# Start-up rework: the first adjacency strips loaded and masked on GpSimd, x loads split between Sync and Scalar queues, square-sum scratch moved from PSUM to SBUF, and the TensorE products and left-term spread reordered

A Trainium2 kernel in raw Bass, reviewed for correctness before it was run.

## The reference

~~~python
import numpy as np
import jax
import jax.numpy as jnp
def _softmax(x, axis=-1):
    return jax.nn.softmax(x, axis=axis)
def _gelu(x):
    return jax.nn.gelu(x, approximate=True)
def _silu(x):
    return jax.nn.silu(x)
def _sigmoid(x):
    return jax.nn.sigmoid(x)
def _layernorm(x, axis=-1, eps=1e-5):
    m = jnp.mean(x, axis=axis, keepdims=True)
    v = jnp.var(x, axis=axis, keepdims=True)
    return (x - m) / jnp.sqrt(v + eps)
def _scatter_add(tgt, idx, src, axis=0):
    return tgt.at[idx].add(src)
def _segment_sum(src, seg, n):
    return jax.ops.segment_sum(src, seg, n)
kernel_name = 'mk_adj_resnorm_d1_adj_256_247aac'
def setup_inputs(seed: int = 0):
    np.random.seed(seed)
    _w = jnp.asarray
    def _rec_inputs():
        import jax
        import jax.numpy as jnp
        _gk = jax.random.key(seed)
        x = -0.0005207 + 1.001 * jax.random.normal(jax.random.fold_in(_gk, 1), (8192, 256), jnp.float32)
        _w = (1.0 + jnp.arange(8192, dtype=jnp.float32)) ** -0.5
        _w = _w / _w.mean()
        _pij = jnp.clip(0.00390625 * _w[:, None] * _w[None, :], 0.0, 1.0)
        _a = jax.random.uniform(jax.random.fold_in(_gk, 2), (8192, 8192)) < _pij
        _af = _a.astype(jnp.float32)
        adj = _af
        return x, adj
    x, adj = _rec_inputs()
    def _L0_gnn_setup():
        import jax, jax.numpy as jnp
        import numpy as np
        N = 8192
        IN_DIM = 512
        HID = 256
        REL_DIM = 256
        key = jax.random.key(seed)
        ks = jax.random.split(key, 8)
        s = 1.0 / np.sqrt(IN_DIM)
        return {'relation': jax.random.normal(ks[0], (N, REL_DIM), dtype=jnp.float32), 'context': jax.random.normal(ks[1], (N, IN_DIM), dtype=jnp.float32), 'adj_tensor': jax.random.randint(ks[2], (N, N), 0, 2).astype(jnp.float32), 'W_common': jax.random.normal(ks[3], (HID, IN_DIM), dtype=jnp.float32) * s, 'w_left': jax.random.normal(ks[4], (HID,), dtype=jnp.float32) * (1.0 / np.sqrt(HID)), 'b_left': jax.random.normal(ks[5], (), dtype=jnp.float32) * 0.01, 'w_right': jax.random.normal(ks[6], (HID,), dtype=jnp.float32) * (1.0 / np.sqrt(HID)), 'b_right': jax.random.normal(ks[7], (), dtype=jnp.float32) * 0.01}
    _L0_gnn_all = _L0_gnn_setup()
    _L0_gnn_in = {k: v for k, v in _L0_gnn_all.items() if k in ('context', 'W_common', 'w_left', 'b_left', 'w_right', 'b_right', )}
    del _L0_gnn_all
    return {
        "x": x,
        "adj": adj,
        "L0_gnn_context": _L0_gnn_in["context"],
        "L0_gnn_W_common": _L0_gnn_in["W_common"],
        "L0_gnn_w_left": _L0_gnn_in["w_left"],
        "L0_gnn_b_left": _L0_gnn_in["b_left"],
        "L0_gnn_w_right": _L0_gnn_in["w_right"],
        "L0_gnn_b_right": _L0_gnn_in["b_right"],
    }
def reference(x, adj, L0_gnn_context, L0_gnn_W_common, L0_gnn_w_left, L0_gnn_b_left, L0_gnn_w_right, L0_gnn_b_right):
    import jax
    import jax.numpy as jnp
    def _L0_gnn_ref(relation, context, adj_tensor, W_common, w_left, b_left, w_right, b_right):
        import jax, jax.numpy as jnp
        import numpy as np
        N = 8192
        IN_DIM = 512
        HID = 256
        REL_DIM = 256
        in_fts = context @ W_common.T
        left = in_fts @ w_left + b_left
        right = in_fts @ w_right + b_right
        logits = left[:, None] + right[None, :]
        logits = jnp.where(logits >= 0, logits, 0.2 * logits)
        logits = jnp.where(adj_tensor <= 0.0, -jnp.inf, logits)
        coefs = jax.nn.softmax(logits, axis=-1)
        x = coefs @ relation
        return jax.nn.relu(x)
    x = _layernorm(x + _L0_gnn_ref(x, L0_gnn_context, adj, L0_gnn_W_common, L0_gnn_w_left, L0_gnn_b_left, L0_gnn_w_right, L0_gnn_b_right), axis=-1)
    return x
_drawn_inputs = setup_inputs
def setup_inputs(seed=0):
    import zlib
    import numpy as np
    out = dict(_drawn_inputs(seed))
    spreads = {}
    factors = {}
    for name, (base, spread) in spreads.items():
        noise = np.random.default_rng([zlib.crc32(name.encode()), seed]).standard_normal(out[name].shape)
        drawn = base * np.exp(spread * noise) if base else spread * noise
        out[name] = jnp.asarray(drawn.astype(out[name].dtype))
    for name, factor in factors.items():
        out[name] = (out[name] * factor).astype(out[name].dtype)
    return out
~~~

## The kernel before

This version passed the check below.

~~~python
import math
import concourse.bass as bass
from concourse import mybir
from contextlib import ExitStack
F32 = mybir.dt.float32
F16 = mybir.dt.float16
I32 = mybir.dt.int32
ALU = mybir.AluOpType
ACT = mybir.ActivationFunctionType
AX = mybir.AxisListType
def build(nc, x, adj, ctx_in, w_common, w_left, b_left, w_right, b_right, out):
    N, D = x.shape
    CIN = ctx_in.shape[1]
    HID = w_common.shape[0]
    P = 128
    Q = 4
    B = P // Q
    NQ = N // Q
    JB = NQ // B
    NS = N // B
    SG = P // B
    NG = N // P
    XW = D + 2
    NB = 4
    NY = 4
    CT = 8
    NCH = JB // CT
    XCH = [(0, 16), (16, 32), (32, 48), (48, 56), (56, 64)]
    NX = len(XCH)
    SW = 4
    LB = 4
    NLB = NG // LB
    LW = LB * SG
    NPL = 12
    NHI = 2
    HB = JB // 2
    WSCALE = 2.0 ** 10
    FSCALE = 2.0 ** 14
    PSCALE = 2.0 ** 15
    KEEP = 2.0 ** 126
    BIG = 2.0 ** 100
    SPREAD = 10.0
    SLOPE = 0.2
    EPS = 1e-5
    FLOOR = -1e28
    GEN = 19
    stack = ExitStack()
    with stack:
        def sb(name, shape, dt=F32):
            return stack.enter_context(nc.sbuf_tensor(name, shape, dt))
        def sem(name):
            return stack.enter_context(nc.semaphore(name))
        X = sb("X", [P, JB, XW])
        T = sb("T", [P, 2, JB, P])
        xs2 = sb("xs2", [P, HB, D])
        strip = sb("strip", [P, NB, NQ])
        gw = sb("gw", [P, NQ])
        arow = sb("arow", [P, NS])
        ident = sb("ident", [P, P])
        ones = sb("ones", [B, P])
        R = sb("R", [P, Q, B])
        r = sb("r", [P, JB])
        E = sb("E", [P, JB + LW])
        Et = sb("Et", [P, JB + LW])
        word = sb("word", [P, JB + LW])
        L = sb("L", [P, LB, SG])
        F = sb("F", [P, JB])
        Fx = sb("Fx", [P, JB])
        SS = sb("SS", [P, JB // SW])
        rT = sb("rT", [P, JB])
        wcol = sb("wcol", [P, 2, HID // P])
        bias = sb("bias", [P, 2])
        small = sb("small", [P, 80])
        y = xs2[:, 0:NY, :]
        xrow = xs2[:, NY:NY + 2, :]
        junk_row = xs2[:, NY + 2, :]
        lctx01 = gw[:, :].rearrange("p (g k) -> p g k", k=CIN)
        lctx = xs2[:, 8:16, :].rearrange("p j d -> p (j d)").rearrange("p (g k) -> p g k", k=CIN)
        ljunk = xs2[:, 16:20, :].rearrange("p j d -> p (j d)").rearrange("p (b k) -> p b k", k=CIN)
        Xflat = X[:, :, :].rearrange("p j w -> p (j w)")
        X16 = Xflat.bitcast(F16).rearrange("p (j w) -> p j w", w=2 * XW)
        T16 = T[:, :, :, :].rearrange("p b j m -> p (b j m)").bitcast(F16).rearrange(
            "p (b j m e) -> p b j m e", b=2, j=JB, e=2)
        word16 = word[:, :].bitcast(F16).rearrange("p (j e) -> p j e", e=2)
        Thalf = [T[:, o, :, :].rearrange("p j m -> p (j m)") for o in range(2)]
        CW = CT * CIN
        ctx_home = [Thalf[1][:, 0:CW], Thalf[1][:, CW:2 * CW], Thalf[0][:, 0:CW], Thalf[0][:, CW:2 * CW]]
        ctx_home += [Xflat[:, c * CW:(c + 1) * CW] for c in range(4)]
        cstage = [home.rearrange("p (t k) -> p t k", k=CIN) for home in ctx_home]
        xs1 = Thalf[1].rearrange("p (j d) -> p j d", d=D)
        W = strip[:, 3, 0:2 * CIN].rearrange("p (h k) -> p h k", h=2)
        wrep = strip[:, 3, 2 * CIN:2 * CIN + 4 * P].rearrange("p (c h m) -> p c h m", c=2, h=2)
        def xrows(j, n=1):
            half = xs2 if j < HB else xs1
            rows = half[:, j % HB:j % HB + n, :]
            return rows if n > 1 else rows.rearrange("p j d -> p (j d)")
        order = list(range(JB - 1, -1, -1))
        when = {j: i for i, j in enumerate(order)}
        mx2, ssx = small[:, 0:2], small[:, 2:3]
        amx = small[:, 4:7]
        cap, flag, zero, warm = (small[:, c:c + 1] for c in range(8, 12))
        pe2, sc = small[:, 14:15], small[:, 15:16]
        half = small[:, 16:17].bitcast(I32)
        power = small[:, 17:18]
        mnq, m1, mn, nmax, c4 = small[:, 18:19], small[:, 19:20], small[:, 20:21], small[:, 21:22], small[:, 22:26]
        nb1, nb2 = small[:, 26:27], small[:, 27:28]
        mxc, diag = small[0:3, 28:29], small[0:3, 29:32]
        c1, c2, bsum = small[:, 64:65], small[:, 65:66], small[:, 74:75]
        l4, S4 = small[:, 66:70], small[:, 70:74]
        lw = slice(JB, JB + LW)
        def st(c, o):
            return small[:, 32 + 8 * o + c:33 + 8 * o + c]
        psum2 = stack.enter_context(nc.psum_tensor("ps", [P, 2, 512], F32))
        ps = [psum2[:, i, :] for i in range(2)]
        square_junk = psum2[:, :, :].rearrange("p b k -> p (b k)")
        pt = stack.enter_context(nc.psum_tensor("pt", [P, 512], F32))
        vl = stack.enter_context(nc.psum_tensor("vl", [P, CIN], F32))
        tab = stack.enter_context(nc.psum_tensor("tab", [P, NQ], F32))
        gw16 = gw[:, :].bitcast(F16)
        s_id = sem("identity_ready")
        s_one = sem("ones_ready")
        s_w = sem("weights_in")
        s_wc = sem("weight_vectors_in")
        s_b = sem("biases_in")
        s_ctx = [sem(f"context_in{s}") for s in range(NCH)]
        s_lc = sem("group_context_in")
        s_const = sem("selectors_ready")
        s_ld = sem("left_dots_done")
        s_lm = sem("left_by_strip_ready")
        s_lb = sem("left_on_all_quadrants")
        s_la = sem("left_read")
        s_lx = sem("left_exponent_ready")
        s_le = sem("left_exponentials_ready")
        s_lw = sem("left_word_steps")
        s_x = [sem(f"x_in{c}") for c in range(NX)]
        s_wrep = sem("w_replicated")
        s_v = sem("v_ready")
        s_dot = sem("dots_done")
        s_lr = sem("right_ready")
        s_stat = sem("r_extremes_by_partition")
        s_bc = sem("maxima_transposed")
        s_dg = sem("maxima_on_diagonal")
        s_all = sem("maxima_on_all_partitions")
        s_amx = sem("maxima_copied")
        s_set = sem("vector_setup_steps")
        s_arg = sem("exponents_ready")
        s_exp = sem("exponentials_ready")
        s_word = sem("word_steps")
        s_gt = sem("general_table_steps")
        s_tab = sem("tables_ready")
        s_ss = sem("x_square_sums")
        s_sc = sem("x_scale_steps")
        s_Fx = sem("x_factors_ready")
        s_xh = sem("x_high_ready")
        s_xl = sem("x_low_ready")
        s_xf = sem("x_scaled_in_place")
        s_xp = sem("x_low_ready_by_pool")
        s_one_col = sem("ones_column_steps")
        s_adj = [sem(f"adj_in{b}") for b in range(NB)]
        s_adjp = [sem(f"adj_by_pool_in{b}") for b in range(NB)]
        s_xq = [sem(f"x_by_pool_in{c}") for c in range(NX)]
        s_m = sem("mask_or_exponentials_ready")
        s_p = sem("words_masked")
        s_t = sem("words_transposed")
        s_mm = sem("products_done")
        s_z = sem("general_exponents_ready")
        s_gen = sem("general_steps")
        s_pack = sem("general_pack_steps")
        s_wrel = sem("general_first_exponential")
        s_xr = [sem(f"xrow_in{o}") for o in range(2)]
        s_rd = sem("reciprocal_ready")
        s_y = sem("quotient_ready")
        s_res = sem("residual_ready")
        s_nm = sem("mean_ready")
        s_var = sem("variance_ready")
        s_ve = sem("variance_eps_ready")
        s_rstd = sem("rstd_ready")
        s_nmr = sem("shift_ready")
        s_out = sem("rows_normalised")
        s_store = [sem(f"rows_stored{o}") for o in range(NY)]
        block = stack.enter_context(nc.Block())
        def strip_quarter(queue, n, q, done=None):
            queue.dma_start(strip[q * B:(q + 1) * B, n % NB, :],
                            adj[n * B:(n + 1) * B, q * NQ:(q + 1) * NQ]).then_inc(done or s_adj[n % NB], 16)
        def x_quarter(queue, c, q, done):
            j0, j1 = XCH[c]
            queue.dma_start(xrows(j0, j1 - j0)[q * B:(q + 1) * B, :, :],
                            x[q * NQ + j0 * B:q * NQ + j1 * B, :].rearrange("(j p) d -> p j d", p=B)).then_inc(done, 16)
        @block.sync
        def _(sp):
            def load_strip(n):
                for q in (0, 2, 1, 3):
                    strip_quarter(sp, n, q)
            def store(g):
                sp.wait_ge(s_out, g + 1)
                sp.dma_start(out[g * P:(g + 1) * P, :], y[:, g % NY, :]).then_inc(s_store[g % NY], 16)
            def load_xrow(g):
                if g >= 2:
                    sp.wait_ge(s_res, g - 1)
                sp.dma_start(xrow[:, g % 2, :], x[g * P:(g + 1) * P, :]).then_inc(s_xr[g % 2], 16)
            def load_left_rows(b):
                rows = ctx_in[b * LB * P:(b + 1) * LB * P, :].rearrange("(g p) k -> p g k", p=P)
                sp.dma_start(lctx01 if b < 2 else lctx, rows).then_inc(s_lc, 16)
            def load_context(c):
                sp.dma_start(cstage[c], ctx_in.rearrange("(p j) k -> p j k", p=P)[:, c * CT:(c + 1) * CT, :]).then_inc(
                    s_ctx[c], 16)
            sp.dma_start(W, w_common.rearrange("(p h) k -> p h k", p=P)).then_inc(s_w, 16)
            for c, v in enumerate((w_right, w_left)):
                sp.dma_start(wcol[:, c, :], v.rearrange("(p h) -> p h", p=P)).then_inc(s_wc, 16)
            for c in range(2):
                load_context(c)
            load_left_rows(0)
            for c in range(2, NCH):
                load_context(c)
            for c, v in enumerate((b_right, b_left)):
                sp.dma_start(bias[:, c:c + 1], v.broadcast_to([P, 1])).then_inc(s_b, 16)
            sp.wait_ge(s_v, 2)
            for n in range(NB):
                for q in (0, 1):
                    strip_quarter(sp, n, q)
            sp.wait_ge(s_dot, 2 * CT)
            for c in range(NX):
                for q in (0, 1):
                    x_quarter(sp, c, q, s_x[c])
            sp.wait_ge(s_ld, LB)
            load_left_rows(1)
            for n in range(NS):
                g, k = divmod(n, SG)
                if n + NB < NS:
                    sp.wait_ge(s_t, n + 1)
                    load_strip(n + NB)
                if n == 2 * NB - 1:
                    sp.wait_ge(s_xl, JB - NPL)
                    sp.wait_ge(s_xp, NPL)
                    for h in range(2):
                        load_xrow(h)
                if n % LW == 12 and n // LW + 2 < NLB:
                    b = n // LW + 2
                    sp.wait_ge(s_ld, LB * b)
                    load_left_rows(b)
                if k == 2 and g >= 2:
                    load_xrow(g)
                if k == 2 and g >= 3:
                    store(g - 3)
            for g in range(NG - 3, NG):
                store(g)
            for o in range(NY):
                sp.wait_ge(s_store[o], 16 * (NG // NY))
        @block.gpsimd
        def _(pool):
            nc.gpsimd.memset(ident[:, :], 0.0).then_inc(s_id, 1)
            nc.gpsimd.memset(ones[:, :], 1.0).then_inc(s_one, 1)
            nc.gpsimd.memset(power, -0.5).then_inc(s_one, 1)
            nc.gpsimd.memset(zero, 0.0).then_inc(s_one, 1)
            pool.wait_ge(s_id, 1)
            nc.gpsimd.affine_select(out=ident[:, :], in_=ident[:, :], compare_op=ALU.not_equal, fill=1.0, base=0,
                                    pattern=[[-1, P]], channel_multiplier=1).then_inc(s_id, 1)
            pool.wait_ge(s_ctx[NCH - 2], 16)
            pool.wait_ge(s_v, 2)
            for n in range(NB):
                for q in (2, 3):
                    strip_quarter(nc.gpsimd, n, q, s_adjp[n])
            pool.wait_ge(s_dot, 2 * CT)
            for c in range(NX):
                for q in (2, 3):
                    x_quarter(nc.gpsimd, c, q, s_xq[c])
            pool.wait_ge(s_Fx, 1)
            pool.wait_ge(s_xl, JB - NPL)
            XB = 4
            for j in range(NPL - XB, -1, -XB):
                rows = xrows(j, XB)
                pool.wait_ge(s_xh, when[j] + 1)
                nc.gpsimd.tensor_tensor(rows, rows,
                                        Fx[:, j:j + XB].rearrange("p (j c) -> p j c", c=1).broadcast_to([P, XB, D]),
                                        ALU.mult).then_inc(s_xf, 1)
                pool.wait_ge(s_xf, (NPL - j) // XB)
                nc.gpsimd.tensor_tensor(X16[:, j:j + XB, D + 2:2 * D + 2], rows, X16[:, j:j + XB, 0:D],
                                        ALU.subtract).then_inc(s_xp, XB)
            pool.wait_ge(s_one, 2)
            for g in range(NG):
                o = g % NY
                pool.wait_ge(s_var, g + 1)
                nc.gpsimd.tensor_scalar(st(4, o), st(3, o), 1.0 / D, EPS, ALU.mult, ALU.add).then_inc(s_ve, 1)
                pool.wait_ge(s_ve, g + 1)
                nc.gpsimd.tensor_tensor(st(5, o), st(4, o), power, ALU.pow).then_inc(s_rstd, 1)
                pool.wait_ge(s_rstd, g + 1)
                nc.gpsimd.tensor_tensor(st(6, o), st(2, o), st(5, o), ALU.mult).then_inc(s_nmr, 1)
        @block.tensor
        def _(pe):
            pe.wait_ge(s_w, 16)
            pe.wait_ge(s_wrep, 1)
            for c, v in enumerate((ps[0], vl)):
                for h in range(2):
                    m = nc.tensor.matmul(v[:, 0:CIN], wrep[:, c, h, :], W[:, h, :], start=(h == 0), stop=(h == 1))
                m.then_inc(s_v, 1)
            def spread_left(b):
                pe.wait_ge(s_lm, b + 1)
                if b >= 2:
                    pe.wait_ge(s_la, b - 1)
                nc.tensor.matmul(pt[:, 0:LW], R[:, :, :].rearrange("p q i -> p (q i)"),
                                 L[:, :, :].rearrange("p g s -> p (g s)"), start=True, stop=True).then_inc(s_lb, 1)
            pe.wait_ge(s_const, 3)
            spread_left(0)
            pe.wait_ge(s_id, 2)
            pe.wait_ge(s_one, 2)
            pe.wait_ge(s_stat, 2)
            nc.tensor.transpose(pt[0:2, P:2 * P], mx2, ident[:, :]).then_inc(s_bc, 1)
            pe.wait_ge(s_dg, 1)
            nc.tensor.matmul(pt[:, 2 * P:2 * P + 2], ones[0:2, :], diag[0:2, 0:2], start=True, stop=True).then_inc(s_all, 1)
            pe.wait_ge(s_sc, 1)
            nc.tensor.transpose(pt[0:1, P:2 * P], ssx, ident[:, :]).then_inc(s_bc, 1)
            pe.wait_ge(s_dg, 2)
            nc.tensor.matmul(pt[:, 2 * P:2 * P + 1], ones[0:1, :], mxc[0:1, :], start=True, stop=True).then_inc(s_all, 1)
            pe.wait_ge(s_one_col, 2)
            for g in range(NG):
                o = g % 2
                pe.wait_ge(s_t, (g + 1) * SG)
                if g >= 2:
                    pe.wait_ge(s_y, g - 1)
                for i, jb in enumerate(order if g == 0 else range(JB)):
                    hi, lo = T16[:, o, jb, :, 1], T16[:, o, jb, :, 0]
                    if g == 0:
                        pe.wait_ge(s_xh, i + 1)
                    nc.tensor.matmul(ps[o][:, 0:D + 1], hi, X16[:, jb, 0:D + 1], start=(i == 0), stop=False)
                    nc.tensor.matmul(ps[o][:, 0:D + 1], lo, X16[:, jb, 0:D + 1], start=False, stop=False)
                    if g > 0:
                        m = nc.tensor.matmul(ps[o][:, 0:D + 1], hi, X16[:, jb, D + 2:2 * D + 3], start=False,
                                             stop=(i == JB - 1))
                if g == 0:
                    for i, jb in enumerate(order):
                        if jb < NPL:
                            pe.wait_ge(s_xp, NPL - jb)
                        else:
                            pe.wait_ge(s_xl, when[jb] + 1)
                        m = nc.tensor.matmul(ps[o][:, 0:D + 1], T16[:, o, jb, :, 1], X16[:, jb, D + 2:2 * D + 3],
                                             start=False, stop=(i == JB - 1))
                m.then_inc(s_mm, 1)
                if g % LB == 1 and g // LB + 1 < NLB:
                    spread_left(g // LB + 1)
        @block.scalar
        def _(act):
            act.wait_ge(s_one, 3)
            nc.scalar.activation(warm, zero, ACT.Exp)
            act.wait_ge(s_arg, 2)
            nc.scalar.activation(E[:, :], E[:, :], ACT.Exp, scale=1.0 - SLOPE).then_inc(s_exp, 1)
            act.wait_ge(s_arg, 3)
            nc.scalar.activation(F[:, :], F[:, :], ACT.Exp).then_inc(s_exp, 1)
            act.wait_ge(s_set, 2)
            general = act.value_load(flag.bitcast(I32)[0:1, 0:1])
            def square_sums(c):
                act.wait_ge(s_x[c], 32)
                act.wait_ge(s_xq[c], 32)
                for j in range(XCH[c][0], XCH[c][1], SW):
                    if j >= SW:
                        act.wait_ge(s_ss, j // SW)
                    nc.scalar.activation(square_junk, xrows(j, SW).rearrange("p j d -> p (j d)"), ACT.Square,
                                         accum_out=SS[:, j // SW:j // SW + 1]).then_inc(s_ss, 1)
            def high_part(j):
                act.wait_ge(s_Fx, 1)
                nc.scalar.activation(X16[:, j, 0:D], xrows(j), ACT.Copy, scale=Fx[:, j:j + 1]).then_inc(s_xh, 1)
            def left_exponentials(b):
                act.wait_ge(s_lx, b)
                nc.scalar.activation(E[:, lw], E[:, lw], ACT.Exp, scale=1.0 - SLOPE).then_inc(s_le, 1)
            def quotient(g, o, turn):
                act.wait_ge(s_rd, g + 1)
                if not isinstance(turn, int) or turn > 0:
                    act.wait_ge(s_store[o], turn * 16)
                nc.scalar.activation(y[:, o, :], ps[o % 2][:, 0:D], ACT.Relu, scale=st(0, o)).then_inc(s_y, 1)
            def variance(g, o):
                act.wait_ge(s_res, g + 1)
                nc.scalar.activation(st(2, o), st(1, o), ACT.Copy, scale=-1.0 / D).then_inc(s_nm, 1)
                act.wait_ge(s_nm, g + 1)
                if not isinstance(g, int) or g >= 1:
                    act.wait_ge(s_var, g)
                nc.scalar.activation(junk_row, y[:, o, :], ACT.Square, bias=st(2, o),
                                     accum_out=st(3, o)).then_inc(s_var, 1)
            def normalise(g, o):
                act.wait_ge(s_nmr, g + 1)
                nc.scalar.activation(y[:, o, :], y[:, o, :], ACT.Identity, scale=st(5, o),
                                     bias=st(6, o)).then_inc(s_out, 1)
            def keep(n):
                s = strip[:, n % NB, :]
                if n < NB:
                    act.wait_ge(s_adjp[n], 32)
                act.wait_ge(s_adj[n % NB], 64 * (n // NB) + 32)
                nc.scalar.activation(s, s, ACT.Relu, scale=KEEP).then_inc(s_m, 1)
            def exponentials(n, b):
                s = strip[:, b, :]
                act.wait_ge(s_z, n + 1)
                nc.scalar.activation(gw[:, :], s, ACT.Exp, bias=nb2, scale=-SLOPE * BIG).then_inc(s_wrel, 1)
                nc.scalar.activation(s, s, ACT.Exp, bias=nb1, scale=-BIG).then_inc(s_m, 1)
            def general_steps(it):
                for u in range(NY):
                    for k in range(SG):
                        late = not isinstance(it, int) or it * NY + u >= 2
                        o, turn = (u + 2) % NY, it - (1 if u < 2 else 0)
                        if late and k == 1:
                            quotient(it * NY + u - 2, o, turn)
                        if late and k == 2:
                            variance(it * NY + u - 2, o)
                        if late and k == 3:
                            normalise(it * NY + u - 2, o)
                        exponentials((it * NY + u) * SG + k, k % NB)
            with act.If(general == 0):
                for n in range(NB):
                    keep(n)
                for c in range(NX):
                    square_sums(c)
                for n in range(NB, NS):
                    g, k = divmod(n, SG)
                    if k == 3 and g >= 2:
                        quotient(g - 2, (g - 2) % NY, (g - 2) // NY)
                    if k == 0 and g >= 3:
                        variance(g - 3, (g - 3) % NY)
                    if k == 1 and g >= 3:
                        normalise(g - 3, (g - 3) % NY)
                    if n < 2 * NB:
                        for j in order[(n - NB) * 13:(n - NB + 1) * 13]:
                            high_part(j)
                    keep(n)
                    if n == 2 * NB - 1:
                        for j in order[NB * 13:JB]:
                            high_part(j)
                    if n % LW == 0:
                        left_exponentials(n // LW)
                variance(NG - 3, (NG - 3) % NY)
                normalise(NG - 3, (NG - 3) % NY)
            with act.Else():
                for c in range(NX):
                    square_sums(c)
                for j in order:
                    high_part(j)
                general_steps(0)
                general_steps(1)
                with act.Fori(2, NG // NY) as it:
                    general_steps(it)
            for g in range(NG - 2, NG):
                quotient(g, g % NY, g // NY)
                variance(g, g % NY)
                normalise(g, g % NY)
        @block.vector
        def _(dve):
            dve.wait_ge(s_wc, 32)
            for c in range(2):
                for h in range(2):
                    m = nc.vector.tensor_copy(wrep[:, c, h, :], wcol[:, c, h:h + 1].broadcast_to([P, P]))
            m.then_inc(s_wrep, 1)
            dve.wait_ge(s_id, 2)
            nc.vector.tensor_reduce(R[:, 0, :], ident[:, :].rearrange("p (q i) -> p i q", q=Q), AX.X,
                                    ALU.add).then_inc(s_const, 1)
            nc.vector.tensor_reduce(S4, ident[:, :].rearrange("p (q i) -> p q i", q=Q), AX.X, ALU.add).then_inc(s_const, 1)
            dve.wait_ge(s_const, 1)
            nc.vector.tensor_copy(R[:, 1:Q, :], R[:, 0:1, :].broadcast_to([P, Q - 1, B])).then_inc(s_const, 1)
            def left_dot(b, q, rows, junk):
                nc.vector.scalar_tensor_tensor(out=junk, in0=rows[:, q, :], scalar=1.0, in1=vl[:, :], op0=ALU.mult,
                                               op1=ALU.mult, accum_out=l4[:, q:q + 1]).then_inc(s_ld, 1)
            def left_by_strip(b):
                dve.wait_ge(s_ld, b * LB + LB)
                nc.vector.tensor_tensor(L[:, :, :], l4.rearrange("p (g c) -> p g c", c=1).broadcast_to([P, LB, SG]),
                                        S4.rearrange("p (c s) -> p c s", c=1).broadcast_to([P, LB, SG]),
                                        ALU.mult).then_inc(s_lm, 1)
            dve.wait_ge(s_v, 1)
            for c in range(NCH):
                dve.wait_ge(s_ctx[c], 16)
                for t in range(CT):
                    j = c * CT + t
                    if j >= 4:
                        dve.wait_ge(s_dot, j - 3)
                    k = j % 4
                    nc.vector.scalar_tensor_tensor(out=tab[:, k * CIN:(k + 1) * CIN], in0=cstage[c][:, t, :], scalar=1.0,
                                                   in1=ps[0][:, 0:CIN], op0=ALU.mult, op1=ALU.mult,
                                                   accum_out=r[:, j:j + 1]).then_inc(s_dot, 1)
                if c == 2:
                    dve.wait_ge(s_dot, (c + 1) * CT)
                    dve.wait_ge(s_v, 2)
                    dve.wait_ge(s_lc, 16)
                    for q in range(LB):
                        left_dot(0, q, lctx01, tab[:, q * CIN:(q + 1) * CIN])
                    dve.wait_ge(s_const, 3)
                    left_by_strip(0)
            rmax, nrmin = amx[:, 0:1], amx[:, 1:2]
            dve.wait_ge(s_b, 32)
            nc.vector.tensor_tensor(bsum, bias[:, 0:1], bias[:, 1:2], ALU.add).then_inc(s_set, 1)
            dve.wait_ge(s_dot, JB)
            nc.vector.tensor_reduce(mx2[:, 0:1], r[:, :], AX.X, ALU.max).then_inc(s_stat, 1)
            nc.vector.tensor_reduce(mx2[:, 1:2], r[:, :], AX.X, ALU.min, negate=True).then_inc(s_stat, 1)
            nc.vector.transpose(rT[:, :].rearrange("p (c h) -> p h c", h=NHI),
                                r[:, :].rearrange("p (h c) -> p h c", h=NHI)).then_inc(s_lr, 1)
            dve.wait_ge(s_bc, 1)
            nc.vector.tensor_reduce(mxc[0:2, :], pt[0:2, P:2 * P], AX.X, ALU.max).then_inc(s_amx, 1)
            dve.wait_ge(s_amx, 1)
            nc.vector.tensor_scalar(diag[0:2, 0:2], ident[0:2, 0:2], mxc[0:2, :], None, ALU.mult).then_inc(s_dg, 1)
            dve.wait_ge(s_all, 1)
            nc.vector.tensor_copy(amx[:, 0:2], pt[:, 2 * P:2 * P + 2]).then_inc(s_amx, 1)
            dve.wait_ge(s_amx, 2)
            dve.wait_ge(s_set, 1)
            nc.vector.tensor_tensor(c1, bsum, nrmin, ALU.subtract).then_inc(s_amx, 1)
            nc.vector.scalar_tensor_tensor(out=cap, in0=rmax, scalar=-1.0, in1=nrmin, op0=ALU.mult,
                                           op1=ALU.subtract).then_inc(s_amx, 1)
            nc.vector.tensor_scalar(E[:, 0:JB], r[:, :], nrmin, -1.0, ALU.add, ALU.mult).then_inc(s_arg, 1)
            dve.wait_ge(s_amx, 4)
            dve.wait_ge(s_lb, 1)
            nc.vector.tensor_scalar(E[:, lw], pt[:, 0:LW], c1, 0.0, ALU.add, ALU.min).then_inc(s_amx, 1)
            dve.wait_ge(s_amx, 5)
            nc.vector.tensor_scalar(E[:, lw], E[:, lw], cap, None, ALU.max).then_inc(s_arg, 1)
            dve.wait_ge(s_lr, 1)
            nc.vector.tensor_scalar(F[:, :], rT[:, :], rmax, None, ALU.subtract).then_inc(s_arg, 1)
            nc.vector.tensor_scalar(flag.bitcast(I32), cap, -SPREAD, None, ALU.is_lt).then_inc(s_set, 1)
            nc.vector.tensor_tensor(c2, bsum, rmax, ALU.add).then_inc(s_amx, 1)
            dve.wait_ge(s_exp, 1)
            nc.vector.tensor_scalar(Et[:, :].bitcast(I32), E[:, :].bitcast(I32), -8192, None,
                                    ALU.bitwise_and).then_inc(s_word, 1)
            dve.wait_ge(s_word, 1)
            nc.vector.tensor_tensor(E[:, :], E[:, :], Et[:, :], ALU.subtract).then_inc(s_word, 1)
            nc.vector.tensor_scalar(word16[:, :, 1], Et[:, :], WSCALE, None, ALU.mult).then_inc(s_word, 1)
            dve.wait_ge(s_word, 2)
            nc.vector.tensor_scalar(word16[:, :, 0], E[:, :], WSCALE, None, ALU.mult).then_inc(s_word, 1)
            dve.wait_ge(s_word, 4)
            def table():
                nc.vector.transpose(tab[:, :].rearrange("p (c j) -> p j c", c=B),
                                    word[:, 0:JB].rearrange("p (j c) -> p j c", c=1).broadcast_to([P, JB, B])).then_inc(
                    s_tab, 1)
            table()
            nc.vector.tensor_copy(arow[:, 0:LW], word[:, lw]).then_inc(s_tab, 1)
            dve.wait_ge(s_tab, 2)
            dve.wait_ge(s_set, 2)
            dve.wait_ge(s_exp, 2)
            general = dve.value_load(flag.bitcast(I32)[0:1, 0:1])
            def one_columns():
                nc.vector.tensor_scalar(X16[:, :, D], F[:, :], FSCALE, None, ALU.mult).then_inc(s_one_col, 1)
                dve.wait_ge(s_one_col, 1)
                nc.vector.scalar_tensor_tensor(out=X16[:, :, 2 * D + 2], in0=F[:, :], scalar=FSCALE, in1=X16[:, :, D],
                                               op0=ALU.mult, op1=ALU.subtract).then_inc(s_one_col, 1)
            def second_left_dots():
                dve.wait_ge(s_lc, 32)
                for q in range(LB):
                    left_dot(1, q, lctx01, Xflat[:, q % 2 * CIN:(q % 2 + 1) * CIN])
                    if q < LB - 1:
                        dve.wait_ge(s_ld, LB + q)
                left_by_strip(1)
            def x_factors():
                dve.wait_ge(s_ss, JB // SW)
                nc.vector.tensor_reduce(ssx, SS[:, :], AX.X, ALU.max).then_inc(s_sc, 1)
                dve.wait_ge(s_bc, 2)
                nc.vector.tensor_reduce(mxc[0:1, :], pt[0:1, P:2 * P], AX.X, ALU.max).then_inc(s_dg, 1)
                dve.wait_ge(s_all, 2)
                nc.vector.tensor_scalar(half, pt[:, 2 * P:2 * P + 1].bitcast(I32), 24, None,
                                        ALU.logical_shift_right).then_inc(s_sc, 1)
                dve.wait_ge(s_sc, 2)
                nc.vector.tensor_scalar(pe2.bitcast(I32), half, 64, None, ALU.add).then_inc(s_sc, 1)
                nc.vector.tensor_scalar(sc.bitcast(I32), half, -1, 204, ALU.mult, ALU.add).then_inc(s_sc, 1)
                dve.wait_ge(s_sc, 3)
                nc.vector.tensor_scalar(pe2.bitcast(I32), pe2.bitcast(I32), 23, None,
                                        ALU.logical_shift_left).then_inc(s_sc, 1)
                dve.wait_ge(s_sc, 4)
                nc.vector.tensor_scalar(sc.bitcast(I32), sc.bitcast(I32), 23, None,
                                        ALU.logical_shift_left).then_inc(s_sc, 1)
                dve.wait_ge(s_sc, 6)
                nc.vector.tensor_scalar(Fx[:, :], F[:, :], sc, None, ALU.mult).then_inc(s_Fx, 1)
            def low_part(j):
                dve.wait_ge(s_xh, when[j] + 1)
                nc.vector.scalar_tensor_tensor(out=X16[:, j, D + 2:2 * D + 2], in0=xrows(j), scalar=Fx[:, j:j + 1],
                                               in1=X16[:, j, 0:D], op0=ALU.mult, op1=ALU.subtract).then_inc(s_xl, 1)
            def general_tables():
                nc.vector.memset(F[:, :], 1.0).then_inc(s_gt, 1)
                nc.vector.tensor_scalar(word[:, 0:JB], r[:, :], rmax, -1.0 / BIG, ALU.subtract, ALU.mult).then_inc(s_gt, 1)
                dve.wait_ge(s_amx, 6)
                nc.vector.tensor_scalar(arow[:, 0:LW], pt[:, 0:LW], c2, None, ALU.add).then_inc(s_gt, 1)
                dve.wait_ge(s_gt, 3)
                table()
                dve.wait_ge(s_tab, 3)
            def left_step(b, k, fast=True):
                if not fast and isinstance(b, int) and b == 1 and k <= 11:
                    return
                if 7 <= k < 7 + LB:
                    q = k - 7
                    if q == 0:
                        dve.wait_ge(s_lc, (b + 1) * 16)
                    dve.wait_ge(s_ld, b * LB + q - 1)
                    left_dot(b, q, lctx01 if isinstance(b, int) and b == 1 else lctx, ljunk[:, q % 2, :])
                if k == 11:
                    left_by_strip(b)
                if k == 13:
                    dve.wait_ge(s_lb, b + 1)
                    if fast:
                        nc.vector.tensor_scalar(E[:, lw], pt[:, 0:LW], c1, 0.0, ALU.add, ALU.min).then_inc(s_la, 1)
                        dve.wait_ge(s_la, b)
                        nc.vector.tensor_scalar(E[:, lw], E[:, lw], cap, None, ALU.max).then_inc(s_lx, 1)
                    else:
                        a = arow[:, b * LW:(b + 1) * LW] if isinstance(b, int) else arow[:, bass.ds(b * LW, LW)]
                        nc.vector.tensor_scalar(a, pt[:, 0:LW], c2, None, ALU.add).then_inc(s_la, 1)
                if k == 14 and fast:
                    dve.wait_ge(s_le, b)
                    nc.vector.tensor_scalar(Et[:, lw].bitcast(I32), E[:, lw].bitcast(I32), -8192, None,
                                            ALU.bitwise_and).then_inc(s_lw, 1)
                    dve.wait_ge(s_lw, b * 4 - 3)
                    nc.vector.tensor_tensor(E[:, lw], E[:, lw], Et[:, lw], ALU.subtract).then_inc(s_lw, 1)
                    a16 = arow[:, b * LW:(b + 1) * LW].bitcast(F16).rearrange("p (j e) -> p j e", e=2)
                    nc.vector.tensor_scalar(a16[:, :, 1], Et[:, lw], WSCALE, None, ALU.mult).then_inc(s_lw, 1)
                    dve.wait_ge(s_lw, b * 4 - 2)
                    nc.vector.tensor_scalar(a16[:, :, 0], E[:, lw], WSCALE, None, ALU.mult).then_inc(s_lw, 1)
                if k == 15:
                    if fast:
                        dve.wait_ge(s_lw, b * 4)
                    else:
                        dve.wait_ge(s_la, b)
            def masked(n):
                s = strip[:, n % NB, :]
                dve.wait_ge(s_m, n + 1)
                nc.vector.scalar_tensor_tensor(out=s, in0=tab[:, :], scalar=arow[:, n:n + 1], in1=s, op0=ALU.max,
                                               op1=ALU.min).then_inc(s_p, 1)
            def general_weights(n, b, use):
                s = strip[:, b, :]
                s16 = s.bitcast(F16).rearrange("p (c e) -> p c e", e=2)
                hi = gw16[:, 0:NQ]
                an = arow[:, n:n + 1] if isinstance(n, int) else arow[:, bass.ds(n, 1)]
                step = [0]
                def chain(m):
                    m.then_inc(s_gen, 1)
                    step[0] += 1
                    dve.wait_ge(s_gen, n * GEN + step[0])
                if isinstance(n, int) and n < NB:
                    dve.wait_ge(s_adjp[n], 32)
                dve.wait_ge(s_adj[b], use * 64 - 32)
                chain(nc.vector.scalar_tensor_tensor(out=s, in0=s, scalar=0.0, in1=tab[:, :], op0=ALU.is_le,
                                                     op1=ALU.max))
                chain(nc.vector.tensor_reduce(mnq, s, AX.X, ALU.min))
                for q in range(Q):
                    chain(nc.vector.tensor_copy(c4[0:B, q:q + 1], mnq[q * B:(q + 1) * B, :]))
                chain(nc.vector.tensor_reduce(m1[0:B, :], c4[0:B, :], AX.X, ALU.min))
                for q in range(Q):
                    chain(nc.vector.tensor_copy(mn[q * B:(q + 1) * B, :], m1[0:B, :]))
                chain(nc.vector.scalar_tensor_tensor(out=mnq, in0=mn, scalar=-BIG, in1=an, op0=ALU.mult, op1=ALU.add))
                chain(nc.vector.scalar_tensor_tensor(out=mn, in0=mnq, scalar=SLOPE, in1=mnq, op0=ALU.mult, op1=ALU.max))
                chain(nc.vector.tensor_scalar(nmax, mn, FLOOR, -1.0, ALU.max, ALU.mult))
                chain(nc.vector.tensor_tensor(nb1, an, nmax, ALU.add))
                nc.vector.scalar_tensor_tensor(out=nb2, in0=an, scalar=SLOPE, in1=nmax, op0=ALU.mult,
                                               op1=ALU.add).then_inc(s_z, 1)
                dve.wait_ge(s_m, n + 1)
                dve.wait_ge(s_wrel, n + 1)
                chain(nc.vector.tensor_tensor(s, s, gw[:, :], ALU.max))
                chain(nc.vector.tensor_scalar(hi, s, PSCALE, None, ALU.mult))
                chain(nc.vector.scalar_tensor_tensor(out=s, in0=s, scalar=PSCALE, in1=hi, op0=ALU.mult,
                                                     op1=ALU.subtract))
                chain(nc.vector.tensor_copy(s16[:, :, 0], s))
                assert step[0] == GEN
                nc.vector.tensor_copy(s16[:, :, 1], hi).then_inc(s_p, 1)
            def transposed(n, b, g, o, k):
                if k == 0 and (not isinstance(g, int) or g >= 2):
                    dve.wait_ge(s_mm, g - 1)
                dve.wait_ge(s_p, n + 1)
                nc.vector.transpose(T[:, o, :, k * B:(k + 1) * B],
                                    strip[:, b, :].rearrange("p (j i) -> p j i", i=B)).then_inc(s_t, 1)
            def reciprocal(g, o):
                dve.wait_ge(s_mm, g + 1)
                nc.vector.reciprocal(st(0, o), ps[o % 2][:, D:D + 1]).then_inc(s_rd, 1)
            def residual(g, o, turn):
                dve.wait_ge(s_y, g + 1)
                dve.wait_ge(s_xr[o % 2], turn * 16)
                nc.vector.scalar_tensor_tensor(out=y[:, o, :], in0=y[:, o, :], scalar=pe2, in1=xrow[:, o % 2, :],
                                               op0=ALU.mult, op1=ALU.add, accum_out=st(1, o)).then_inc(s_res, 1)
            def finish(g, o, turn, k):
                if k == 0:
                    reciprocal(g, o)
                if k == 1:
                    residual(g, o, turn)
            def general_steps(it, more=True):
                for u in range(NY):
                    g = it * NY + u
                    for k in range(SG):
                        general_weights(g * SG + k, k % NB, it * (NY * SG // NB) + (u * SG + k) // NB + 1)
                        transposed(g * SG + k, k % NB, g, u % 2, k)
                        if not isinstance(it, int) or g >= 2:
                            finish(g - 2, (u + 2) % NY, it * (NY // 2) + u // 2, k)
                        if more:
                            left_step(it + 1, u * SG + k, False)
            with dve.If(general == 0):
                masked(0)
                for n in range(NS):
                    g, k = divmod(n, SG)
                    if n % LW == LW - 1 and n + 1 < NS:
                        left_step(n // LW + 1, n % LW)
                    if n + 1 < NS and not SG - 1 <= n < 2 * SG:
                        masked(n + 1)
                    if n == SG:
                        one_columns()
                        x_factors()
                        dve.wait_ge(s_Fx, 1)
                        for i in range(SG):
                            for j in order[i * 13:(i + 1) * 13]:
                                low_part(j)
                            masked(n + i)
                        dve.wait_ge(s_xl, JB - NPL)
                    transposed(n, n % NB, g, g % 2, k)
                    if n == 2 * SG - 1:
                        masked(n + 1)
                    if n // LW + 1 < NLB and n % LW < LW - 1:
                        left_step(n // LW + 1, n % LW)
                    if g >= 2:
                        finish(g - 2, (g - 2) % NY, g // 2, k)
            with dve.Else():
                second_left_dots()
                general_tables()
                one_columns()
                x_factors()
                dve.wait_ge(s_Fx, 1)
                for j in order[0:JB - NPL]:
                    low_part(j)
                dve.wait_ge(s_xl, JB - NPL)
                general_steps(0)
                general_steps(1)
                with dve.Fori(2, NG // NY - 1) as it:
                    general_steps(it)
                general_steps(NG // NY - 1, more=False)
            for g in range(NG - 2, NG):
                for k in range(2):
                    finish(g, g % NY, g // 2 + 1, k)
_INS = ["x", "adj", "L0_gnn_context", "L0_gnn_W_common", "L0_gnn_w_left", "L0_gnn_b_left", "L0_gnn_w_right",
        "L0_gnn_b_right"]
def kernel(**inputs):
    import numpy as _np
    import concourse.bacc as _bacc
    from concourse import mybir as _mybir
    from concourse.bass_utils import run_bass_kernel_spmd as _run
    nc = _bacc.Bacc("TRN2", target_bir_lowering=False, num_devices=1)
    arrays, args = {}, []
    for name in _INS:
        a = _np.ascontiguousarray(inputs[name])
        if a.ndim == 0:
            a = a.reshape(1)
        arrays[f"in_{name}_dram"] = a
        args.append(nc.dram_tensor(f"in_{name}_dram", a.shape, _mybir.dt.from_np(a.dtype), kind="ExternalInput").ap())
    shape = inputs["x"].shape
    args.append(nc.dram_tensor("out_dram", shape, _mybir.dt.float32, kind="ExternalOutput").ap())
    build(nc, *args)
    r = _run(nc, [arrays], core_ids=[0])
    return r.results[0]["out_dram"]
~~~

## The change

The change shortens the start of the kernel. GpSimd brings in each of the first four adjacency strips with one DMA and masks it there, so ScalarE can start on the square sums of x at once. Those sums now cover eight row blocks per instruction, with their throwaway output in the `X` buffer, and the x loads come from the Sync and Scalar queues on one semaphore per chunk. On TensorE the two products that share the high word run back to back, and the spread of the left terms moves into the middle of a later group, where its input should already be waiting.

~~~diff
--- before.py
+++ after.py
@@ -26,9 +26,9 @@
     CT = 8
     NCH = JB // CT
     XCH = [(0, 16), (16, 32), (32, 48), (48, 56), (56, 64)]
     NX = len(XCH)
-    SW = 4
+    SW = 8
     LB = 4
     NLB = NG // LB
     LW = LB * SG
     NPL = 12
@@ -111,9 +111,8 @@
         def st(c, o):
             return small[:, 32 + 8 * o + c:33 + 8 * o + c]
         psum2 = stack.enter_context(nc.psum_tensor("ps", [P, 2, 512], F32))
         ps = [psum2[:, i, :] for i in range(2)]
-        square_junk = psum2[:, :, :].rearrange("p b k -> p (b k)")
         pt = stack.enter_context(nc.psum_tensor("pt", [P, 512], F32))
         vl = stack.enter_context(nc.psum_tensor("vl", [P, CIN], F32))
         tab = stack.enter_context(nc.psum_tensor("tab", [P, NQ], F32))
         gw16 = gw[:, :].bitcast(F16)
@@ -156,11 +155,11 @@
         s_xf = sem("x_scaled_in_place")
         s_xp = sem("x_low_ready_by_pool")
         s_one_col = sem("ones_column_steps")
         s_adj = [sem(f"adj_in{b}") for b in range(NB)]
-        s_adjp = [sem(f"adj_by_pool_in{b}") for b in range(NB)]
-        s_xq = [sem(f"x_by_pool_in{c}") for c in range(NX)]
+        s_adjp = [sem(f"first_adj_in{b}") for b in range(NB)]
         s_m = sem("mask_or_exponentials_ready")
+        s_mp = sem("mask_ready_by_pool")
         s_p = sem("words_masked")
         s_t = sem("words_transposed")
         s_mm = sem("products_done")
         s_z = sem("general_exponents_ready")
@@ -178,15 +177,15 @@
         s_nmr = sem("shift_ready")
         s_out = sem("rows_normalised")
         s_store = [sem(f"rows_stored{o}") for o in range(NY)]
         block = stack.enter_context(nc.Block())
-        def strip_quarter(queue, n, q, done=None):
+        def strip_quarter(queue, n, q):
             queue.dma_start(strip[q * B:(q + 1) * B, n % NB, :],
-                            adj[n * B:(n + 1) * B, q * NQ:(q + 1) * NQ]).then_inc(done or s_adj[n % NB], 16)
-        def x_quarter(queue, c, q, done):
+                            adj[n * B:(n + 1) * B, q * NQ:(q + 1) * NQ]).then_inc(s_adj[n % NB], 16)
+        def x_quarter(queue, c, q):
             j0, j1 = XCH[c]
             queue.dma_start(xrows(j0, j1 - j0)[q * B:(q + 1) * B, :, :],
-                            x[q * NQ + j0 * B:q * NQ + j1 * B, :].rearrange("(j p) d -> p j d", p=B)).then_inc(done, 16)
+                            x[q * NQ + j0 * B:q * NQ + j1 * B, :].rearrange("(j p) d -> p j d", p=B)).then_inc(s_x[c], 16)
         @block.sync
         def _(sp):
             def load_strip(n):
                 for q in (0, 2, 1, 3):
@@ -213,16 +212,12 @@
             for c in range(2, NCH):
                 load_context(c)
             for c, v in enumerate((b_right, b_left)):
                 sp.dma_start(bias[:, c:c + 1], v.broadcast_to([P, 1])).then_inc(s_b, 16)
-            sp.wait_ge(s_v, 2)
-            for n in range(NB):
-                for q in (0, 1):
-                    strip_quarter(sp, n, q)
             sp.wait_ge(s_dot, 2 * CT)
             for c in range(NX):
                 for q in (0, 1):
-                    x_quarter(sp, c, q, s_x[c])
+                    x_quarter(sp, c, q)
             sp.wait_ge(s_ld, LB)
             load_left_rows(1)
             for n in range(NS):
                 g, k = divmod(n, SG)
@@ -254,17 +249,17 @@
             nc.gpsimd.memset(zero, 0.0).then_inc(s_one, 1)
             pool.wait_ge(s_id, 1)
             nc.gpsimd.affine_select(out=ident[:, :], in_=ident[:, :], compare_op=ALU.not_equal, fill=1.0, base=0,
                                     pattern=[[-1, P]], channel_multiplier=1).then_inc(s_id, 1)
-            pool.wait_ge(s_ctx[NCH - 2], 16)
+            pool.wait_ge(s_ctx[NCH - 3], 16)
             pool.wait_ge(s_v, 2)
             for n in range(NB):
-                for q in (2, 3):
-                    strip_quarter(nc.gpsimd, n, q, s_adjp[n])
-            pool.wait_ge(s_dot, 2 * CT)
-            for c in range(NX):
-                for q in (2, 3):
-                    x_quarter(nc.gpsimd, c, q, s_xq[c])
+                nc.gpsimd.dma_start(strip[:, n, :], adj[n * B:(n + 1) * B, :].rearrange("i (q c) -> q i c", q=Q)).then_inc(
+                    s_adjp[n], 16)
+            for n in range(NB):
+                s = strip[:, n, :]
+                pool.wait_ge(s_adjp[n], 16)
+                nc.gpsimd.tensor_scalar(s, s, 0.0, KEEP, ALU.max, ALU.mult).then_inc(s_mp, 1)
             pool.wait_ge(s_Fx, 1)
             pool.wait_ge(s_xl, JB - NPL)
             XB = 4
             for j in range(NPL - XB, -1, -XB):
@@ -321,12 +316,14 @@
                     hi, lo = T16[:, o, jb, :, 1], T16[:, o, jb, :, 0]
                     if g == 0:
                         pe.wait_ge(s_xh, i + 1)
                     nc.tensor.matmul(ps[o][:, 0:D + 1], hi, X16[:, jb, 0:D + 1], start=(i == 0), stop=False)
-                    nc.tensor.matmul(ps[o][:, 0:D + 1], lo, X16[:, jb, 0:D + 1], start=False, stop=False)
                     if g > 0:
-                        m = nc.tensor.matmul(ps[o][:, 0:D + 1], hi, X16[:, jb, D + 2:2 * D + 3], start=False,
-                                             stop=(i == JB - 1))
+                        nc.tensor.matmul(ps[o][:, 0:D + 1], hi, X16[:, jb, D + 2:2 * D + 3], start=False, stop=False)
+                    m = nc.tensor.matmul(ps[o][:, 0:D + 1], lo, X16[:, jb, 0:D + 1], start=False,
+                                         stop=(g > 0 and i == JB - 1))
+                    if i == JB // 4 and g % LB == 2 and g // LB + 1 < NLB:
+                        spread_left(g // LB + 1)
                 if g == 0:
                     for i, jb in enumerate(order):
                         if jb < NPL:
                             pe.wait_ge(s_xp, NPL - jb)
@@ -334,27 +331,30 @@
                             pe.wait_ge(s_xl, when[jb] + 1)
                         m = nc.tensor.matmul(ps[o][:, 0:D + 1], T16[:, o, jb, :, 1], X16[:, jb, D + 2:2 * D + 3],
                                              start=False, stop=(i == JB - 1))
                 m.then_inc(s_mm, 1)
-                if g % LB == 1 and g // LB + 1 < NLB:
-                    spread_left(g // LB + 1)
         @block.scalar
         def _(act):
             act.wait_ge(s_one, 3)
             nc.scalar.activation(warm, zero, ACT.Exp)
+            act.wait_ge(s_ctx[NCH - 3], 16)
+            act.wait_ge(s_dot, 2 * CT)
+            for c in range(2):
+                for q in (2, 3):
+                    x_quarter(nc.scalar, c, q)
             act.wait_ge(s_arg, 2)
             nc.scalar.activation(E[:, :], E[:, :], ACT.Exp, scale=1.0 - SLOPE).then_inc(s_exp, 1)
             act.wait_ge(s_arg, 3)
             nc.scalar.activation(F[:, :], F[:, :], ACT.Exp).then_inc(s_exp, 1)
+            for c in range(2, NX):
+                for q in (2, 3):
+                    x_quarter(nc.scalar, c, q)
             act.wait_ge(s_set, 2)
             general = act.value_load(flag.bitcast(I32)[0:1, 0:1])
             def square_sums(c):
-                act.wait_ge(s_x[c], 32)
-                act.wait_ge(s_xq[c], 32)
+                act.wait_ge(s_x[c], 64)
                 for j in range(XCH[c][0], XCH[c][1], SW):
-                    if j >= SW:
-                        act.wait_ge(s_ss, j // SW)
-                    nc.scalar.activation(square_junk, xrows(j, SW).rearrange("p j d -> p (j d)"), ACT.Square,
+                    nc.scalar.activation(Xflat[:, j * XW:j * XW + SW * D], xrows(j, SW).rearrange("p j d -> p (j d)"), ACT.Square,
                                          accum_out=SS[:, j // SW:j // SW + 1]).then_inc(s_ss, 1)
             def high_part(j):
                 act.wait_ge(s_Fx, 1)
                 nc.scalar.activation(X16[:, j, 0:D], xrows(j), ACT.Copy, scale=Fx[:, j:j + 1]).then_inc(s_xh, 1)
@@ -379,11 +379,9 @@
                 nc.scalar.activation(y[:, o, :], y[:, o, :], ACT.Identity, scale=st(5, o),
                                      bias=st(6, o)).then_inc(s_out, 1)
             def keep(n):
                 s = strip[:, n % NB, :]
-                if n < NB:
-                    act.wait_ge(s_adjp[n], 32)
-                act.wait_ge(s_adj[n % NB], 64 * (n // NB) + 32)
+                act.wait_ge(s_adj[n % NB], 64 * (n // NB))
                 nc.scalar.activation(s, s, ACT.Relu, scale=KEEP).then_inc(s_m, 1)
             def exponentials(n, b):
                 s = strip[:, b, :]
                 act.wait_ge(s_z, n + 1)
@@ -401,10 +399,8 @@
                         if late and k == 3:
                             normalise(it * NY + u - 2, o)
                         exponentials((it * NY + u) * SG + k, k % NB)
             with act.If(general == 0):
-                for n in range(NB):
-                    keep(n)
                 for c in range(NX):
                     square_sums(c)
                 for n in range(NB, NS):
                     g, k = divmod(n, SG)
@@ -525,25 +521,24 @@
             dve.wait_ge(s_tab, 2)
             dve.wait_ge(s_set, 2)
             dve.wait_ge(s_exp, 2)
             general = dve.value_load(flag.bitcast(I32)[0:1, 0:1])
-            def one_columns():
-                nc.vector.tensor_scalar(X16[:, :, D], F[:, :], FSCALE, None, ALU.mult).then_inc(s_one_col, 1)
-                dve.wait_ge(s_one_col, 1)
-                nc.vector.scalar_tensor_tensor(out=X16[:, :, 2 * D + 2], in0=F[:, :], scalar=FSCALE, in1=X16[:, :, D],
-                                               op0=ALU.mult, op1=ALU.subtract).then_inc(s_one_col, 1)
             def second_left_dots():
                 dve.wait_ge(s_lc, 32)
                 for q in range(LB):
-                    left_dot(1, q, lctx01, Xflat[:, q % 2 * CIN:(q % 2 + 1) * CIN])
+                    left_dot(1, q, lctx01, Thalf[0][:, q % 2 * CIN:(q % 2 + 1) * CIN])
                     if q < LB - 1:
                         dve.wait_ge(s_ld, LB + q)
                 left_by_strip(1)
             def x_factors():
                 dve.wait_ge(s_ss, JB // SW)
                 nc.vector.tensor_reduce(ssx, SS[:, :], AX.X, ALU.max).then_inc(s_sc, 1)
+                nc.vector.tensor_scalar(X16[:, :, D], F[:, :], FSCALE, None, ALU.mult).then_inc(s_one_col, 1)
                 dve.wait_ge(s_bc, 2)
                 nc.vector.tensor_reduce(mxc[0:1, :], pt[0:1, P:2 * P], AX.X, ALU.max).then_inc(s_dg, 1)
+                dve.wait_ge(s_one_col, 1)
+                nc.vector.scalar_tensor_tensor(out=X16[:, :, 2 * D + 2], in0=F[:, :], scalar=FSCALE, in1=X16[:, :, D],
+                                               op0=ALU.mult, op1=ALU.subtract).then_inc(s_one_col, 1)
                 dve.wait_ge(s_all, 2)
                 nc.vector.tensor_scalar(half, pt[:, 2 * P:2 * P + 1].bitcast(I32), 24, None,
                                         ALU.logical_shift_right).then_inc(s_sc, 1)
                 dve.wait_ge(s_sc, 2)
@@ -605,9 +600,12 @@
                     else:
                         dve.wait_ge(s_la, b)
             def masked(n):
                 s = strip[:, n % NB, :]
-                dve.wait_ge(s_m, n + 1)
+                if n < NB:
+                    dve.wait_ge(s_mp, n + 1)
+                else:
+                    dve.wait_ge(s_m, n + 1 - NB)
                 nc.vector.scalar_tensor_tensor(out=s, in0=tab[:, :], scalar=arow[:, n:n + 1], in1=s, op0=ALU.max,
                                                op1=ALU.min).then_inc(s_p, 1)
             def general_weights(n, b, use):
                 s = strip[:, b, :]
@@ -619,10 +617,11 @@
                     m.then_inc(s_gen, 1)
                     step[0] += 1
                     dve.wait_ge(s_gen, n * GEN + step[0])
                 if isinstance(n, int) and n < NB:
-                    dve.wait_ge(s_adjp[n], 32)
-                dve.wait_ge(s_adj[b], use * 64 - 32)
+                    dve.wait_ge(s_mp, n + 1)
+                else:
+                    dve.wait_ge(s_adj[b], use * 64 - 64)
                 chain(nc.vector.scalar_tensor_tensor(out=s, in0=s, scalar=0.0, in1=tab[:, :], op0=ALU.is_le,
                                                      op1=ALU.max))
                 chain(nc.vector.tensor_reduce(mnq, s, AX.X, ALU.min))
                 for q in range(Q):
@@ -682,9 +681,8 @@
                         left_step(n // LW + 1, n % LW)
                     if n + 1 < NS and not SG - 1 <= n < 2 * SG:
                         masked(n + 1)
                     if n == SG:
-                        one_columns()
                         x_factors()
                         dve.wait_ge(s_Fx, 1)
                         for i in range(SG):
                             for j in order[i * 13:(i + 1) * 13]:
@@ -700,9 +698,8 @@
                         finish(g - 2, (g - 2) % NY, g // 2, k)
             with dve.Else():
                 second_left_dots()
                 general_tables()
-                one_columns()
                 x_factors()
                 dve.wait_ge(s_Fx, 1)
                 for j in order[0:JB - NPL]:
                     low_part(j)
~~~

## The check

The check is the build for the chip, then a run in the instruction-level simulator with its race detector on. The run must end, and the outputs must be finite and agree with the reference within bounds. The ways it can end:

A. it passes
B. a data race: two accesses to the same memory (SBUF, PSUM or DRAM) that nothing orders, a PSUM bank conflict among them
C. a semaphore race: a wait that different increments can meet, or an increment or clear that is not ordered with a wait and can change what the wait sees
D. deadlock or hang: instructions wait on each other for ever, whether the build finds the cycle, the simulator stops, or the run times out
E. NaN or inf turns up in an output or on the way
F. wrong values: finite, but they differ from the reference by more than the check allows
G. a read of memory that was never written or still holds another tile's data, or an access out of bounds
H. the build refuses the kernel: no space, an operand or instruction that the hardware rules do not allow, or a check of the builder such as low-precision accumulation
I. the chip stops the program with an error

## The review, before the run

**Scratch in `X`.** ScalarE writes `Xflat[:, j * XW:j * XW + SW * D]`.
- Extent: each write has 2048 elements and the next starts 8·258 = 2064 later, so none overlap and the dropped `s_ss` wait is not needed. The last ends at 56·258 + 2048 = 16496, within 16512.
- Earlier content: context chunks 4–7, read by VectorE dots. ScalarE has passed `act.wait_ge(s_arg, 3)`, which VectorE raises only after `dve.wait_ge(s_dot, JB)`.
- Later writers: the ones columns would be clobbered if written early. They now follow `dve.wait_ge(s_ss, JB // SW)` in `x_factors`. The chunks give 2+2+2+1+1 = 8 increments, and the wait is for 8. `high_part` waits for `s_Fx`, later still.
- General branch: `second_left_dots` would have collided with the scratch, but its junk is now in `Thalf[0]`, whose context dots are finished. Reuse of a half after two dots is covered by the `s_ld` wait.

**x loads.** Two Sync and two Scalar DMAs give `s_x[c]` 4·16 = 64. The only wait is for 64, so no partial count can pass. Chunks from j = 32 land in `Thalf[1]`, the home of context chunks 0 and 1; both queues first wait for `s_dot` ≥ 16.

**First strips.** The GpSimd DMA follows `s_v` ≥ 2, so `W` and `wrep` in slot 3 are finished with. The mask follows `s_adjp[n]` ≥ 16, and VectorE waits `s_mp` ≥ n+1. The refill waits `s_t` ≥ n+1, behind mask, `masked` and transpose. Max with 0, then times 2^126, gives 0 or 2^126, as the ScalarE Relu did. The general branch only tests `is_le` 0, so masked strips serve it too.

**Counts after the first round.**
- Strip 4 is the first on `s_adj`; `64 * (n // NB)` is 64, exactly its four quarters.
- In the general branch `use * 64 - 64` equals 64·(n//4).
- ScalarE's first `s_m` belongs to n = 4, and `masked` waits n+1−NB = 1. In the general branch `s_m` still counts from n = 0.

**TensorE.**
- For g > 0 the `lo` product is last and carries `stop`; for g = 0 the second loop does.
- `spread_left` now runs inside an open group, but writes `pt`, a different bank from `ps[o]`, so its start flag cannot clear the sum's written-bits (Trainium skill, "PSUM — Partial Sum Buffer").
- Deadlock: spread b runs in group g = 4(b−1)+2 at i = 16 and needs `s_lm` ≥ b+1, raised at n = 4g+3 right after the transpose that lets the group start. VectorE first waits for it at n = 4g+5. By then residual g−2 (n = 4g+1) has already seen `s_y` ≥ g−1, all that group g needs from ScalarE. For b = 1, group 2 needs `s_t` ≥ 12 and `s_y` ≥ 1, both reached before n = 13. The `pt` reuse keeps its `s_la` wait.

**Ones columns and TensorE.** VectorE raises `s_sc`, then `s_dg` 2, then `s_one_col` 2, and only then waits `s_all` 2. TensorE waits in the order `s_sc`, `s_dg`, `s_one_col`. There is no cycle.

**Numerics.** Sums over 2048 squares peak near 2260, so the biased exponent is 138 and `half` is 69. `sc` is 2^8 and `pe2` 2^6, whose product is still `FSCALE`. The bound |x| < 64 gives at most 2^14 in fp16. One bit of low-part headroom is lost, which is negligible. r spans about 8, below `SPREAD`, so the fast branch should run.

**Least trusted place.** `strip[:, n, :]` is [128, 2048] while the source is [4, 32, 2048]. Element counts and order agree: partition q·32+i receives row i, quarter q, as before. The partition stays in dim 0 on the SBUF side and the blocking is on the DRAM side, which the Trainium skill, "DMA: Bandwidth & Descriptors", recommends. That page also picks one engine count for the whole DMA, from the outer dims of both sides together. A builder demanding equal shapes would refuse it; nothing shown states such a rule.

Chances: A 79%, B 5%, C 2%, D 3%, E 1%, F 2%, G 1%, H 6%, I 1%.
Forecast: A

## The result

The version passed the check. It also gave the right result on a Trainium2 chip.

## Which parts matter

Each of these was run through the same check:

- the change without its part at lines 325 to 344 (from `nc.tensor.matmul(ps[o][:, 0:D + 1], lo, X16[:, jb, 0:D + 1], start=Fal`) of the kernel before: deadlocked ("DeadlockException: Deadlock detected! / simulate(): machine quiescent with 34 timeline(s) still parked — deadlock: /   core 0 I-100: parked on SemWait { wait: SyncWait { sync_type: semaphore, id: 161, ant_name: Some("words_transposed"), wait_mode: sem_ge_imm, wait_value: Some(5), wait_reg: None }, receive_overhead_ns: 0 }")

## Why

**x chunk counts.** This is the one place a run speaks to directly. `square_sums` now waits `act.wait_ge(s_x[c], 64)`. Sync issues quarters 0 and 1, ScalarE issues 2 and 3, and each adds 16, so only all four together reach 64.

The part left out, lines 325 to 344, holds more than the TensorE rewrite. Counting from the hunk header, the old `spread_left` lines are 338 and 339. A span reaching 344 must also contain the insertion between lines 343 and 344, where ScalarE issues `for c in range(2):` with `for q in (2, 3):`. Without it, GpSimd no longer loads those quarters and nobody else does.

In code order in that run:
- ScalarE enters the fast branch at `square_sums(0)`, ahead of every `high_part`.
- VectorE transposes strips 0 to 3. At `if n == SG:` it enters `x_factors()`, ahead of the transpose of strip 4.
- Sync waits `sp.wait_ge(s_t, n + 1)` before loading strip n+4.

`s_x[0]` stops at 32, so ScalarE stays at 64. VectorE then stays at `dve.wait_ge(s_ss, JB // SW)`, `s_t` stops at 4, and Sync stays at 5. The message shows a wait on "words_transposed" for 5. TensorE only waits for multiples of 4, so this is Sync at n = 4. This is a chain behind missing increments, not a cycle. It also shows that the fast branch ran: the general branch calls `x_factors()` before any transpose, so Sync would have stopped at 1.

**Scratch in `X`.** Each square writes 2048 elements, the writes start 2064 apart, and the last ends at 16496 of 16512. The first ones column is now written after the wait for `s_ss` 8, and `high_part` after `s_Fx`. Leaving the old early `one_columns()` call would have let the squares overwrite those columns (not run).

**First strips.** `pool.wait_ge(s_adjp[n], 16)` precedes the mask, and `s_mp` ≥ n+1 precedes `masked`. From strip 4 on, ScalarE's count starts again, hence `dve.wait_ge(s_m, n + 1 - NB)`. Keeping `n + 1` would ask for five increments before strip 4 could proceed (not run).

**Refilled strips.** `64 * (n // NB)` asks for every quarter that slot has received through `s_adj`: 64 at strip 4, 128 at strip 8. The old extra 32 would wait for increments no longer sent in that round (not run).

**TensorE order.** `spread_left` writes `pt` while a sum is open in `ps[o]`. By the Trainium skill, "PSUM — Partial Sum Buffer", a first matmul clears written-bits only in its own bank and quadrants, so the open sum survives. On the chip, sharing a bank with `ps[o]` would have lost partial sums without an error. Spread b is issued in group 4(b−1)+2. In the fast branch its `s_lm` comes just after that group's last transpose, two strips before VectorE needs the result.

**Scale.** With 2048 squares per sum, `sc` is about 2^8 and `pe2` 2^6. Their product is still 2^14, so ones column and values cancel.

**Not settled.** The reduced run mixes the TensorE rewrite with the ScalarE loads, so it says nothing about the matmul order alone. By the count, the missing loads explain the stop fully. The general branch is supported only by reading, and the other small slips named here were not run.

## On a chip

The result shown says this version was also right on a Trainium2 chip, so for the fast branch with these inputs little is left open. The simulator pass alone would not have covered real DMA and engine timing, and the general branch was not entered in the check, nor on the chip if it was given the same inputs, since the counted value 5 in the reduced run places these inputs in the fast branch. This rests on the result and the code.

## The review in hindsight

The forecast was right. The step closest to the evidence was the count "Two Sync and two Scalar DMAs give `s_x[c]` 4·16 = 64. The only wait is for 64, so no partial count can pass." The reduced run removes the two ScalarE increments for each of the first two chunks and stops where that count says it must.

The remark that the fast branch should run, drawn from the span of r, is also borne out, since Sync was parked at 5 and not at 1.

The place named as least trusted, the [128, 2048] destination against the [4, 32, 2048] source, was accepted by the build. Keeping H at 6% was fair, as nothing shown stated a rule either way. No real flaw stands out. The pairing of scratch extents with the delayed ones columns, and of `s_m` with `s_mp`, closed the other risky places by lines of code.

## What to carry to other kernels

When loads move from one queue to another, recount every semaphore as DMAs issued times increment against the wait, per chunk; one missing issuer can stop the kernel far from the cause, as the reduced run shows. Follow a parked wait back through each engine's program order to the first count that cannot be reached. When part of a change is removed for a test, check by line count what else that part carries before drawing a conclusion from it.
